# A change to a kernel

A Trainium2 kernel in raw Bass. Each change is traced through the code before it is run; then its result is given, and at the end why.

## The inputs

From the reference program:

~~~python
kernel_name = 'mk_adaln_ffn_d1_seqx_r4_9f8172'
~~~

The reference program's inputs, by name, type and shape:

~~~text
x: float32 [64, 64, 1024]
itok_B_8_3872: int32 [64]
L0_cond_log_dt: float32 [64]
L0_cond_C: float32 [64, 64, 2]
L0_cond_log_A_real: float32 [64, 64]
L0_cond_A_imag: float32 [64, 64]
L0_cond_D: float32 [64]
L0_ffn_A: float32 [64, 16, 1024]
L0_ffn_B: float32 [64, 1024, 16]
L0_ffn_Wr: float32 [64, 1024]
~~~

## The kernel

This version passes the check below. Parts that the changes do not touch are left out, as marked.

~~~python
from contextlib import ExitStack
import concourse.bass as bass
from concourse import mybir
P = 128
B, H, L = 64, 64, 1024
N = 64
E, R = 64, 16
D = L
ER = E * R
HT = P // B
TILES = H // HT
NC = L // P
NE = ER // P
EW = ER + E
HALF = 512
TOPK = 16
SCALING = 32.0 / 16
W = P + 2
FED = NC - 1
MIDDLE = 4
NS = FED * B
QUAD, PAIR = 32, 16
SWAP = [(i + PAIR) % QUAD for i in range(QUAD)]
PAD = P - 1
EXACT = 2
KROW = 2 * P
NEG = -3.0e38
F32 = mybir.dt.float32
F32R = mybir.dt.float32r
I32 = mybir.dt.int32
BF16 = mybir.dt.bfloat16
ALU = mybir.AluOpType
ACT = mybir.ActivationFunctionType
ROUND = 12582912.0
LOG2E = 1.4426950408889634
LN2_HI, LN2_LO = 0.693359375, -2.12194440e-4
INV_2PI = 0.15915494309189535
TWO_PI_1, TWO_PI_2, TWO_PI_3 = 6.28125, 0.0019350051879882812, 3.0199159819e-07
TWO_PI, PI = 6.2831850, 3.1415925
def build(nc, xt, x, length, parameters, a_t, b_t, wr_t, out):
    def rows(array, t, i):
        return bass.AP(array.tensor, t * (HT * L) + i * L, [[H * L, B], [1, L]])
    with ExitStack() as ctx:
        def sb(name, shape, dt=F32, where=ctx):
            return where.enter_context(nc.sbuf_tensor(name, shape, dt))
        def ps(name, shape):
            return ctx.enter_context(nc.psum_tensor(name, shape, F32))
        def sem(name):
            return ctx.enter_context(nc.semaphore(name))
        def in_place(name, shape):
            with ExitStack() as loaded:
                arrived = sb(name + "_in", shape, where=loaded)
            return arrived, sb(name + "_lo", shape, F32R)
        a_hi = sb("a_hi", [P, NC, EW], F32R)
        a_in, a_lo = in_place("a", [P, NC, EW])
        b_in, b_lo = in_place("b", [P, NE, D])
        xt_in = sb("xt_in", [P, HT, NC * B])
        t_hi, t_lo = sb("t_hi", [P, HT, P], F32R), sb("t_lo", [P, HT, P], F32R)
        args, turned = sb("args", [P, HT, 2, W]), sb("turned", [P, HT, 2, W])
        decay = sb("decay", [P, HT, W])
        powers = sb("powers", [P, HT, 2, W])
        out_raw = sb("out_raw", [P, HT, W])
        o_hi, o_lo = sb("o_hi", [P, HT, W], F32R), sb("o_lo", [P, HT, W], F32R)
        in_hi, in_lo = sb("in_hi", [P, HT, P], F32R), sb("in_lo", [P, HT, P], F32R)
        k_sb = sb("k_sb", [P, HT, KROW])
        z = sb("z", [P, FED, HT, B])
        swapped, part = sb("swapped", [P, HT, B]), sb("part", [P, HT, B])
        y_m = sb("y_m", [P, NC, P])
        y_hi, y_lo = sb("y_hi", [P, NC, P], F32R), sb("y_lo", [P, NC, P], F32R)
        x_in = sb("x_in", [P, D])
        g_hi, g_lo = sb("g_hi", [P, NE, P], F32R), sb("g_lo", [P, NE, P], F32R)
        hg = sb("hg", [P, D])
        mask = sb("mask", [P, NC, B], BF16)
        ident = sb("ident", [P, P])
        real = sb("real", [P, P], F32R)
        top_a, top_b = sb("top_a", [P, 8]), sb("top_b", [P, 8])
        score_sb = sb("score_sb", [P, E])
        rest_a, rest_b = sb("rest_a", [P, E]), sb("rest_b", [P, E])
        neg_max, gate_sum, gate_scale = sb("neg_max", [P, 1]), sb("gate_sum", [P, 2]), sb("gate_scale", [P, 1])
        exp_all, exp_rest, gates = sb("exp_all", [P, E]), sb("exp_rest", [P, E]), sb("gates", [P, E])
        rates, turns = sb("rates", [P, H]), sb("turns", [P, H])
# ... lines 82 to 87 left out
        with ExitStack() as early:
            def scratch(name, shape, dt=F32):
                return sb(name, shape, dt, early)
            par = scratch("par", [P, 6, H])
            len_i, len_f = scratch("len_i", [P, B], I32), scratch("len_f", [P, B])
# ... lines 93 to 110 left out
        H_PARTS = [(turn_ps[:, 0, 0:EW - 768], 768, EW - 768, ER - 768),
# ... lines 112 to 118 left out
        ENDS = [(out_ps[:, 0, :], slice(0, HALF)), (out_ps[:, 1, 0:HALF // 2], slice(HALF, HALF + HALF // 2)),
                (h_ps[:, 0, 0:HALF // 2], slice(HALF + HALF // 2, D))]
        HALVES = [(out_ps[:, half, :], slice(half * HALF, (half + 1) * HALF)) for half in range(2)]
        s_par, s_len, s_xt, s_x, s_out, s_t = (sem(n) for n in ("s_par", "s_len", "s_xt", "s_x", "s_out", "s_t"))
        s_w = [sem(f"s_w{i}") for i in range(1 + NC + NE)]
        s_iota, s_ident, s_calc, s_zeroed = sem("s_iota"), sem("s_ident"), sem("s_calc"), sem("s_zeroed")
        s_minus, s_rest_ps, s_blo, s_conv0, s_ym0 = (sem(n) for n in ("s_minus", "s_rest_ps", "s_blo", "s_conv0", "s_ym0"))
        s_mask, s_rates, s_tanh, s_turns, s_sins, s_far, s_farwave = (
            sem(n) for n in ("s_mask", "s_rates", "s_tanh", "s_turns", "s_sins", "s_far", "s_farwave"))
        s_whi, s_wlo = sem("s_whi"), sem("s_wlo")
        s_theta, s_whole, s_args, s_sine, s_decay, s_powers, s_other, s_raw = (
            sem(n) for n in ("s_theta", "s_whole", "s_args", "s_sine", "s_decay", "s_powers", "s_other", "s_raw"))
        s_ohi, s_olo, s_turned, s_inhi, s_inlo, s_kps, s_kcopy, s_kdone = (
            sem(n) for n in ("s_ohi", "s_olo", "s_turned", "s_inhi", "s_inlo", "s_kps", "s_kcopy", "s_kdone"))
        s_thi, s_tlo, s_xhi, s_xlo, s_near = (sem(n) for n in ("s_thi", "s_tlo", "s_xhi", "s_xlo", "s_near"))
        s_fed, s_first, s_swap, s_part, s_state, s_zhi, s_zlo = (
            sem(n) for n in ("s_fed", "s_first", "s_swap", "s_part", "s_state", "s_zhi", "s_zlo"))
        s_conv, s_ym, s_yhi, s_ylo = sem("s_conv"), sem("s_ym"), sem("s_yhi"), sem("s_ylo")
        s_router, s_negmax, s_rest, s_exp, s_passed, s_scale = (
            sem(n) for n in ("s_router", "s_negmax", "s_rest", "s_exp", "s_passed", "s_scale"))
        s_up, s_hg, s_turn, s_ghi, s_glo, s_down, s_o = (sem(n) for n in ("s_up", "s_hg", "s_turn", "s_ghi", "s_glo", "s_down", "s_o"))
        loads = [(wr_t, a_in[:, :, ER:EW], a_hi[:, :, ER:EW], a_lo[:, :, ER:EW])]
        loads += [(a_t[:, c, :], a_in[:, c, 0:ER], a_hi[:, c, 0:ER], a_lo[:, c, 0:ER]) for c in range(NC)]
        FIRST_B = len(loads)
        loads += [(b_t[:, c, :], b_in[:, c, :], b_hi[:, c, :], b_lo[:, c, :]) for c in range(NE)]
        EARLY = [FIRST_B + c for c in (4,)]
        MIDST = [FIRST_B + c for c in (5, 6, 7, 3, 2, 1, 0)]
        LATE = list(range(FIRST_B))
        HIGH = EARLY + MIDST + LATE
        FIRST, LOOP, END = -3, EXACT, TILES - 3
        block = ctx.enter_context(nc.Block())
        @block.sync
        def _(sp):
            def load_weights(i):
                source, arrived, _, _ = loads[i]
                sp.dma_start(arrived, source).then_inc(s_w[i], 16)
            def load_x(t):
                sp.dma_start(xt_in[:, :, :], xt[bass.ds(t, 1), :, :].rearrange("t p n -> (t p) n")).then_inc(s_xt, 16)
            def fetch_rows(t):
                for i in range(HT):
                    sp.dma_start(x_in[i * B:(i + 1) * B, :], rows(x, t, i)).then_inc(s_x, 16)
            def load_near(t):
                sp.wait_ge(s_near, t)
                sp.wait_ge(s_kdone, t + 1)
                for i in range(HT):
                    row = k_sb[i * B:i * B + 1, i, :]
                    shifted = bass.AP(row.tensor, row.offset, [[HT * KROW, 1], [1, P], [1, P]])
                    sp.dma_start(t_lo[:, i, :].bitcast(F32), shifted).then_inc(s_t, 16)
            for quad in range(P // QUAD):
                first = quad * QUAD
                sp.dma_start(par[first:first + PAIR, :, :], parameters[quad * PAIR:(quad + 1) * PAIR, :, :]).then_inc(s_par, 16)
            sp.dma_start(xt_in[:, :, :], xt[0, :, :]).then_inc(s_xt, 16)
            for i in EARLY:
                load_weights(i)
            for i in LATE[:5] + MIDST[:3] + LATE[5:] + MIDST[3:]:
                load_weights(i)
            fetch_rows(0)
            sp.wait_ge(s_near, 1)
            load_x(1)
            load_near(1)
            sp.wait_ge(s_near, 2)
            load_x(2)
            def step(t, prep=True, table=True, last=False):
                if table:
                    sp.wait_ge(s_xlo, t + 3 - EXACT)
                    load_x(t + 3)
                if prep:
                    load_near(t + 2)
                if last:
                    for n, (_, columns) in enumerate(ENDS):
                        sp.wait_ge(s_o, 2 * t + n + 1)
                        sp.dma_start(rows(out, t, 0)[:, columns], x_in[0:B, columns]).then_inc(s_out, 16)
                else:
                    sp.wait_ge(s_o, 2 * t + 2)
                    for i in range(HT):
                        sp.dma_start(rows(out, t, i), x_in[i * B:(i + 1) * B, :]).then_inc(s_out, 16)
                    sp.wait_ge(s_out, HT * (16 * t + 16))
                    fetch_rows(t + 1)
            for t in range(LOOP):
                step(t)
            with sp.Fori(LOOP, END) as t:
                step(t)
            step(TILES - 3, table=False)
            step(TILES - 2, prep=False, table=False)
            step(TILES - 1, prep=False, table=False, last=True)
            sp.wait_ge(s_out, 16 * HT * (TILES - 1 + len(ENDS)))
        @block.gpsimd
        def _(pool):
            pool.iota(row_i[:, :], pattern=[[0, 1]], base=0, channel_multiplier=1).then_inc(s_iota, 1)
            pool.iota(grid_i[:, :], pattern=[[1, W]], base=0, channel_multiplier=0).then_inc(s_iota, 1)
            pool.iota(pos_i[:, :], pattern=[[P, NC]], base=0, channel_multiplier=1).then_inc(s_iota, 1)
            pool.memset(ident[:, :], 0.0).then_inc(s_ident, 1)
            pool.wait_ge(s_ident, 1)
            pool.affine_select(out=ident[:, :], in_=ident[:, :], compare_op=ALU.not_equal, fill=1.0,
                               base=0, pattern=[[-1, P]], channel_multiplier=1).then_inc(s_ident, 1)
            pool.memset(minus_f[:, :], 0.0).then_inc(s_minus, 1)
            pool.wait_ge(s_minus, 1)
            pool.affine_select(out=minus_f[:, :], in_=minus_f[:, :], compare_op=ALU.not_equal, fill=-1.0,
                               base=0, pattern=[[-1, P]], channel_multiplier=1).then_inc(s_minus, 1)
            pool.memset(k_sb[:, :, :], 0.0).then_inc(s_zeroed, 1)
        @block.scalar
        def _(act):
            def split_weights(i):
                act.wait_ge(s_w[i], 16)
                _, arrived, hi, _ = loads[i]
                act.activation(hi, arrived, ACT.Copy).then_inc(s_whi, 1)
            def low_weights(n):
                act.wait_ge(s_rest_ps, n + 1)
                _, _, _, lo = loads[EARLY[n]]
                for half in range(2):
                    act.activation(lo[:, half * HALF:(half + 1) * HALF], turn_ps[:, half, :], ACT.Copy).then_inc(s_blo, 1)
            def theta(t):
                if not (isinstance(t, int) and t == 0):
                    act.wait_ge(s_sine, t)
                for i in range(HT):
                    turn = turns[:, bass.ds(HT * t + i, 1)]
                    act.activation(args[:, i, 0, :], grid[:, :], ACT.Identity, scale=turn, bias=phase_own[:, :]).then_inc(s_theta, 1)
                    act.activation(args[:, i, 1, :], grid[:, :], ACT.Identity, scale=turn, bias=phase_other[:, :]).then_inc(s_theta, 1)
            def sines(t):
                act.wait_ge(s_args, t + 1)
                act.activation(turned[:, :, :, :], args[:, :, :, :], ACT.Sin, scale=TWO_PI).then_inc(s_sine, 1)
            def decays(t):
                if not (isinstance(t, int) and t == 0):
                    act.wait_ge(s_powers, t)
                for i in range(HT):
                    act.activation(decay[:, i, :], grid[:, :], ACT.Exp, scale=rates[:, bass.ds(HT * t + i, 1)]).then_inc(s_decay, 1)
            def high_out(t):
                act.wait_ge(s_raw, HT * t + HT)
                act.wait_ge(s_conv, HT * t)
                act.activation(o_hi[:, :, :], out_raw[:, :, :], ACT.Copy).then_inc(s_ohi, 1)
            def high_in(t):
                act.wait_ge(s_turned, t + 1)
                act.activation(in_hi[:, :, :], in_ps, ACT.Copy).then_inc(s_inhi, 1)
            def whole_in(t, source):
                act.wait_ge(s_turned, t + 1)
                act.activation(in_whole[:, :, :], source, ACT.Copy).then_inc(s_inhi, 1)
            def copy_k(t, source=k_ps):
                act.wait_ge(s_kps, t + 1)
                if isinstance(t, int) and t == 0:
                    act.wait_ge(s_zeroed, 1)
                else:
                    act.wait_ge(s_t, HT * 16 * t)
                act.activation(k_sb[:, :, PAD:PAD + P], source, ACT.Copy).then_inc(s_kcopy, 1)
            def high_near(t):
                act.wait_ge(s_t, HT * (16 * t + 16))
                act.activation(t_hi[:, :, :], t_lo[:, :, :].bitcast(F32), ACT.Copy).then_inc(s_thi, 1)
            def high_z(t):
                act.wait_ge(s_state, HT * (FED - 1) * (t + 1))
                act.activation(z_hi[:, :, :, :], z[:, :, :, :], ACT.Copy).then_inc(s_zhi, 1)
            def high_x(t):
                act.wait_ge(s_xt, 16 * t + 16)
                act.wait_ge(s_near, t)
                act.activation(xt_hi[:, :, :], xt_in[:, :, :], ACT.Copy).then_inc(s_xhi, 1)
            def high_y(t, i):
                act.wait_ge(s_ym, HT * t + i + 1)
                act.activation(y_hi[:, :, i * B:(i + 1) * B], y_m[:, :, i * B:(i + 1) * B], ACT.Copy).then_inc(s_yhi, 1)
            for quad in range(P // QUAD):
                first = quad * QUAD + PAIR
                act.dma_start(par[first:first + PAIR, :, :], parameters[quad * PAIR:(quad + 1) * PAIR, :, :]).then_inc(s_par, 16)
            act.wait_ge(s_rates, 1)
            act.activation(tanh_half[:, :], rates[:, :], ACT.Tanh, scale=0.5).then_inc(s_tanh, 1)
            decays(0)
            act.activation(far_decay[:, :], rates[:, :], ACT.Exp, scale=float(P)).then_inc(s_farwave, 1)
            act.wait_ge(s_turns, 1)
            act.activation(sin_half[:, :], turns[:, :], ACT.Sin, scale=PI).then_inc(s_sins, 1)
            act.activation(sin_full[:, :], turns[:, :], ACT.Sin, scale=TWO_PI).then_inc(s_sins, 1)
            theta(0)
            act.dma_start(len_i[:, :], length.partition_broadcast(P)).then_inc(s_len, 16)
            split_weights(EARLY[0])
            sines(0)
            whole_in(0, in_ps)
            copy_k(0)
            act.wait_ge(s_far, 1)
            act.activation(far_sin[:, :, :], far_turn[:, :, :], ACT.Sin, scale=TWO_PI).then_inc(s_farwave, 1)
            act.wait_ge(s_kdone, 1)
            for i in range(HT):
                row = k_sb[i * B:i * B + 1, i, :]
                shifted = bass.AP(row.tensor, row.offset, [[HT * KROW, 1], [1, P], [1, P]])
                act.dma_start(t_lo[:, i, :].bitcast(F32), shifted).then_inc(s_t, 16)
            theta(1)
            low_weights(0)
            for i in MIDST[:3]:
                split_weights(i)
            sines(1)
            decays(1)
            theta(2)
            for i in MIDST[3:]:
                split_weights(i)
            def step(t, conv=True, prep=True, table=True, first=False, last_table=False):
                if first:
                    whole_in(1, in_ps_1)
                act.wait_ge(s_negmax, t + 1)
                act.activation(exp_all[:, :], score_sb[:, :], ACT.Exp, bias=neg_max[:, :]).then_inc(s_exp, 1)
                act.wait_ge(s_rest, t + 1)
                act.activation(exp_rest[:, :], rest_b[:, :], ACT.Exp, bias=neg_max[:, :]).then_inc(s_exp, 1)
                if first:
                    copy_k(1, k_ps_1)
                    for i in LATE[:2]:
                        split_weights(i)
                elif conv:
                    high_near(t + 1)
                    high_z(t + 1)
                for n, bank in enumerate((1, 0)):
                    act.wait_ge(s_turn, 2 * t + n + 1)
                    act.activation(g_hi[:, 4 * bank:4 * bank + 4, :].rearrange("p c n -> p (c n)"), turn_ps[:, bank, :],
                                   ACT.Copy).then_inc(s_ghi, 1)
                if first:
                    decays(2)
                    sines(2)
                    theta(3)
                    for i in LATE[2:]:
                        split_weights(i)
                if prep:
                    high_out(t + 2)
                    high_in(t + 2)
                if conv and not first:
                    for i in range(HT):
                        high_y(t + 1, i)
                if prep:
                    high_x(t + 2)
                    copy_k(t + 2)
                if table:
                    sines(t + 3)
                    if not last_table:
                        theta(t + 4)
                    decays(t + 3)
            step(0, first=True)
            step(1)
            with act.Fori(LOOP, END - 1) as t:
                step(t)
            step(TILES - 4, last_table=True)
            step(TILES - 3, table=False)
            step(TILES - 2, prep=False, table=False)
            step(TILES - 1, conv=False, prep=False, table=False)
            for n, (_, columns) in enumerate(ENDS):
                act.wait_ge(s_o, 2 * (TILES - 1) + n + 1)
                act.dma_start(rows(out, TILES - 1, 1)[:, columns], x_in[B:HT * B, columns]).then_inc(s_out, 16)
        @block.vector
        def _(dve):
            calc = [0]
            def link(ins):
                calc[0] += 1
                ins.then_inc(s_calc, 1)
                dve.wait_ge(s_calc, calc[0])
            def mark(ins):
                calc[0] += 1
                ins.then_inc(s_calc, 1)
                return calc[0]
            def after(count):
                dve.wait_ge(s_calc, count)
            def exp_parts(v):
                k, r, q = (tmp[i][:, :, :] for i in range(3))
                link(dve.tensor_scalar(r, v, -87.0, 88.0, ALU.max, ALU.min))
                link(dve.tensor_scalar(k, r, LOG2E, ROUND, ALU.mult, ALU.add))
                link(dve.tensor_scalar(k, k, ROUND, None, ALU.subtract))
                link(dve.scalar_tensor_tensor(out=r, in0=k, scalar=-LN2_HI, in1=r, op0=ALU.mult, op1=ALU.add))
                link(dve.scalar_tensor_tensor(out=r, in0=k, scalar=-LN2_LO, in1=r, op0=ALU.mult, op1=ALU.add))
                dve.tensor_scalar(pow_i[:, :, :], k, 8388608.0, 127.0 * 8388608.0, ALU.mult, ALU.add)
                link(dve.tensor_scalar(q, r, 1.0 / 5040, 1.0 / 720, ALU.mult, ALU.add))
                link(dve.tensor_tensor(out=q, in0=q, in1=r, op=ALU.mult))
                for coefficient in (1.0 / 120, 1.0 / 24, 1.0 / 6, 0.5, 1.0):
                    link(dve.scalar_tensor_tensor(out=q, in0=q, scalar=coefficient, in1=r, op0=ALU.add, op1=ALU.mult))
                return pow_i[:, :, :].bitcast(F32), q
            def arguments(t):
                dve.wait_ge(s_theta, 2 * HT * t + 2 * HT)
                dve.tensor_scalar(powers_tmp, args[:, :, :, :], ROUND, ROUND, ALU.add, ALU.subtract).then_inc(s_whole, 1)
                dve.wait_ge(s_whole, t + 1)
                dve.tensor_tensor(out=args[:, :, :, :], in0=args[:, :, :, :], in1=powers_tmp, op=ALU.subtract).then_inc(s_args, 1)
            def make_powers(t):
                dve.wait_ge(s_sine, t + 1)
                dve.wait_ge(s_decay, HT * t + HT)
                if isinstance(t, int) and 0 < t <= EXACT:
                    dve.wait_ge(s_inhi, t)
                dve.tensor_tensor(out=powers[:, :, :, :], in0=turned[:, :, :, :],
                                  in1=decay[:, :, :].unsqueeze(2).to_broadcast([P, HT, 2, W]), op=ALU.mult).then_inc(s_powers, 1)
            def out_factors(t):
                dve.wait_ge(s_powers, t + 1)
                if isinstance(t, int) and 0 < t <= EXACT:
                    dve.wait_ge(s_conv, HT * t)
                    dve.wait_ge(s_kps, t)
                for i in range(HT):
                    dve.tensor_scalar(out_raw[:, i, :], powers[:, i, 1, :], beta[:, bass.ds(HT * t + i, 1)], None,
                                      ALU.mult).then_inc(s_other, 1)
                for i in range(HT):
                    dve.wait_ge(s_other, HT * t + i + 1)
                    dve.scalar_tensor_tensor(out=out_raw[:, i, :], in0=powers[:, i, 0, :], scalar=alpha[:, bass.ds(HT * t + i, 1)],
                                             in1=out_raw[:, i, :], op0=ALU.mult, op1=ALU.add).then_inc(s_raw, 1)
            def low_out(t):
                dve.wait_ge(s_ohi, t + 1 - EXACT)
                dve.tensor_tensor(out=o_lo[:, :, :], in0=out_raw[:, :, :], in1=o_hi[:, :, :].bitcast(F32), op=ALU.subtract).then_inc(s_olo, 1)
            def low_in(t):
                dve.wait_ge(s_inhi, t + 1)
                dve.tensor_tensor(out=in_lo[:, :, :], in0=in_ps, in1=in_hi[:, :, :].bitcast(F32), op=ALU.subtract).then_inc(s_inlo, 1)
            def add_skip(t):
                dve.wait_ge(s_kcopy, t + 1)
                at_zero = k_sb[:, :, PAD]
                dve.tensor_tensor(out=at_zero, in0=at_zero, in1=skip[:, bass.ds(HT * t, HT)], op=ALU.add).then_inc(s_kdone, 1)
            def low_near(t):
                dve.wait_ge(s_thi, t + 1 - EXACT)
                dve.tensor_tensor(out=t_lo[:, :, :], in0=t_lo[:, :, :].bitcast(F32), in1=t_hi[:, :, :].bitcast(F32),
                                  op=ALU.subtract).then_inc(s_tlo, 1)
            def low_x(t):
                dve.wait_ge(s_xhi, t + 1 - EXACT)
                dve.tensor_tensor(out=xt_lo[:, :, :], in0=xt_in[:, :, :], in1=xt_hi[:, :, :].bitcast(F32),
                                  op=ALU.subtract).then_inc(s_xlo, 1)
            def first_states(t):
                if isinstance(t, int) and 0 < t <= EXACT:
                    dve.wait_ge(s_conv, HT * t)
                for i in range(HT):
                    dve.wait_ge(s_fed, HT * t + i + 1)
                    dve.tensor_copy(z[:, 0, i, :], conv_ps[i][:, 0:B]).then_inc(s_first, 1)
                dve.wait_ge(s_first, HT * t + HT)
            def states(t, chunks):
                n, moves = HT * t, FED - 1
                for c in chunks:
                    for i in range(HT):
                        if c > 1 and i == 0:
                            dve.wait_ge(s_state, moves * n + HT * (c - 1))
                        dve.scalar_tensor_tensor(out=part[:, i, :], in0=z[:, c - 1, i, :], scalar=step_own[:, bass.ds(n + i, 1)],
                                                 in1=conv_ps[i][:, c * B:(c + 1) * B], op0=ALU.mult, op1=ALU.add).then_inc(s_part, 1)
                    dve.stream_shuffle(swapped[:, :, :], z[:, c - 1, :, :], SWAP).then_inc(s_swap, 1)
                    dve.wait_ge(s_part, moves * n + HT * c)
                    for i in range(HT):
                        if i == 0:
                            dve.wait_ge(s_swap, moves * t + c)
                        dve.scalar_tensor_tensor(out=z[:, c, i, :], in0=swapped[:, i, :], scalar=step_other[:, bass.ds(n + i, 1)],
                                                 in1=part[:, i, :], op0=ALU.mult, op1=ALU.add).then_inc(s_state, 1)
            def low_z(t):
                dve.wait_ge(s_zhi, t + 1 - EXACT)
                dve.tensor_tensor(out=z_lo[:, :, :, :], in0=z[:, :, :, :], in1=z_hi[:, :, :, :].bitcast(F32), op=ALU.subtract).then_inc(s_zlo, 1)
            def mask_y(t, i):
                dve.wait_ge(s_conv, HT * t + i + 1)
                dve.tensor_tensor(out=y_m[:, :, i * B:(i + 1) * B], in0=conv_ps[i][:, :].rearrange("p (c b) -> p c b", b=B),
                                  in1=mask[:, :, :], op=ALU.mult).then_inc(s_ym, 1)
            def mask_first(n):
                chunks = slice(n * (NC // 2), (n + 1) * (NC // 2))
                dve.wait_ge(s_conv0 if n == 0 else s_conv, HT)
                for i in range(HT):
                    dve.tensor_tensor(out=y_m[:, chunks, i * B:(i + 1) * B], in0=conv_0[n][:, i, :, :],
                                             in1=mask[:, chunks, :], op=ALU.mult).then_inc(s_ym0 if n == 0 else s_ym, 1)
            def low_y(t, i):
                head = slice(i * B, (i + 1) * B)
                dve.wait_ge(s_yhi, HT * (t - EXACT) + i + 1)
                dve.tensor_tensor(out=y_lo[:, :, head], in0=y_m[:, :, head], in1=y_hi[:, :, head].bitcast(F32),
                                  op=ALU.subtract).then_inc(s_ylo, 1)
            def low_weights(i):
                dve.wait_ge(s_whi, HIGH.index(i) + 1)
                _, arrived, hi, lo = loads[i]
                dve.tensor_tensor(out=lo, in0=arrived, in1=hi.bitcast(F32), op=ALU.subtract).then_inc(s_wlo, 1)
# ... lines 468 to 525 left out
            fraction = mark(dve.scalar_tensor_tensor(out=fi[:, :], in0=whole[:, 0, :], scalar=-1.0, in1=whole[:, 1, :], op0=ALU.mult, op1=ALU.subtract))
            arguments(0)
            after(fraction)
            dve.tensor_tensor(out=fr[:, :], in0=fr[:, :], in1=den, op=ALU.mult)
# ... lines 530 to 561 left out
            states(0, range(4, FED))
            arguments(1)
            mask_first(1)
            for i in MIDST[:3]:
                low_weights(i)
            make_powers(1)
            out_factors(1)
            for i in MIDST[3:5]:
                low_weights(i)
            def gate(t):
                dve.wait_ge(s_up, 3 * t + 1)
# ... lines 573 to 582 left out
                dve.match_replace(out=rest_b[:, :], in_to_replace=top_b[:, :], in_values=rest_a[:, :], imm_value=NEG).then_inc(s_rest, 1)
            def gates_of(t):
                dve.wait_ge(s_exp, 2 * t + 2)
                dve.scalar_tensor_tensor(out=gates[:, :], in0=exp_all[:, :], scalar=1.0, in1=exp_rest[:, :], op0=ALU.mult,
                                         op1=ALU.subtract, accum_out=gate_sum[:, 0:1]).then_inc(s_router, 1)
                dve.wait_ge(s_router, 6 * t + 5)
            def sum_gates():
                dve.tensor_scalar(gate_sum[:, 1:2], gate_sum[:, 0:1], 1.0 / SCALING, None, ALU.mult).then_inc(s_router, 1)
            def gate_part(t, n):
                psum, c0, _, width = H_PARTS[n]
                k0, k1 = c0 // R, (c0 + width) // R
                if n:
                    dve.wait_ge(s_up, 3 * t + n + 1)
                dve.tensor_tensor(out=hg[:, c0:c0 + width].rearrange("p (e r) -> p e r", r=R),
                                  in0=psum[:, 0:width].rearrange("p (e r) -> p e r", r=R),
                                  in1=gates[:, k0:k1].unsqueeze(2).to_broadcast([P, k1 - k0, R]), op=ALU.mult).then_inc(s_hg, 1)
            def low_gated(t, n):
                bank = 1 - n
                dve.wait_ge(s_ghi, 2 * t + n + 1)
                dve.tensor_tensor(out=g_lo[:, 4 * bank:4 * bank + 4, :].rearrange("p c n -> p (c n)"), in0=turn_ps[:, bank, :],
                                  in1=g_hi[:, 4 * bank:4 * bank + 4, :].rearrange("p c n -> p (c n)").bitcast(F32),
                                  op=ALU.subtract).then_inc(s_glo, 1)
            def scale_of(t):
                dve.wait_ge(s_router, 6 * t + 6)
                dve.reciprocal(gate_scale[:, :], gate_sum[:, 1:2]).then_inc(s_scale, 1)
                dve.wait_ge(s_scale, t + 1)
                dve.wait_ge(s_x, HT * (16 * t + 16))
            def add_rows(t, n, pieces=HALVES):
                psum, columns = pieces[n]
                dve.wait_ge(s_down, 2 * t + n + 1)
                dve.scalar_tensor_tensor(out=x_in[:, columns], in0=psum, scalar=gate_scale[:, :],
                                         in1=x_in[:, columns], op0=ALU.mult, op1=ALU.add).then_inc(s_o, 1)
            def first_step():
                gate(0)
                gates_of(0)
                gate_part(0, 0)
                gate_part(0, 1)
                sum_gates()
                arguments(2)
                low_weights(MIDST[5])
                first_states(1)
                states(1, range(1, 2))
                add_skip(1)
                low_weights(MIDST[6])
                gate_part(0, 2)
                low_gated(0, 0)
                states(1, range(2, 4))
                low_gated(0, 1)
                states(1, range(4, FED))
                make_powers(2)
                out_factors(2)
                for i in range(HT):
                    mask_y(1, i)
                low_in(2)
                low_out(2)
                low_x(2)
                scale_of(0)
                add_rows(0, 0)
                arguments(3)
                add_skip(2)
                add_rows(0, 1)
            def step(t, conv=True, prep=True, table=True, weights=(), last=False):
                if conv:
                    first_states(t + 1)
                    states(t + 1, range(1, MIDDLE))
                gate(t)
                if conv:
                    states(t + 1, range(MIDDLE, FED))
                gates_of(t)
                gate_part(t, 0)
                gate_part(t, 1)
                if conv:
                    low_near(t + 1)
                    low_z(t + 1)
                sum_gates()
                gate_part(t, 2)
                if prep:
                    make_powers(t + 2)
                    out_factors(t + 2)
                low_gated(t, 0)
                low_gated(t, 1)
                if conv:
                    for i in range(HT):
                        mask_y(t + 1, i)
                if prep:
                    low_out(t + 2)
                    low_in(t + 2)
                for i in weights[:4]:
                    low_weights(i)
                if conv:
                    for i in range(HT):
                        low_y(t + 1, i)
                if prep:
                    low_x(t + 2)
                for i in weights[4:]:
                    low_weights(i)
                if table:
                    arguments(t + 3)
                scale_of(t)
                if last:
                    for n in range(len(ENDS)):
                        add_rows(t, n, ENDS)
                    return
                add_rows(t, 0)
                if prep:
                    add_skip(t + 2)
                add_rows(t, 1)
            first_step()
            step(1, weights=LATE)
            with dve.Fori(LOOP, END) as t:
                step(t)
            step(TILES - 3, table=False)
            step(TILES - 2, prep=False, table=False)
            step(TILES - 1, conv=False, prep=False, table=False, last=True)
        @block.tensor
        def _(pe):
            def whole_b(n):
                _, arrived, hi, _ = loads[EARLY[n]]
                pe.wait_ge(s_whi, n + 1)
                for half in range(2):
                    columns = slice(half * HALF, (half + 1) * HALF)
                    pe.matmul(turn_ps[:, half, :], ident[:, :], arrived[:, columns], start=True, stop=False)
                    last = pe.matmul(turn_ps[:, half, :], minus[:, :], hi[:, columns], start=False, stop=True)
                last.then_inc(s_rest_ps, 1)
            def turn_in(t, target=in_ps):
                pe.wait_ge(s_powers, t + 1)
                for i in range(HT):
                    last = pe.transpose(target[:, i, :], powers[:, i, 0, 0:P], ident[:, :])
                last.then_inc(s_turned, 1)
            def kernel_row(t):
                pe.wait_ge(s_olo, t + 1 - EXACT)
                pe.matmul(k_ps, real[:, :], o_hi[:, :, 0:P], start=True, stop=False)
                pe.matmul(k_ps, real[:, :], o_lo[:, :, 0:P], start=False, stop=True).then_inc(s_kps, 1)
            def whole_row(t, target):
                pe.wait_ge(s_raw, HT * t + HT)
                pe.matmul(target, real[:, :].bitcast(F32), out_raw[:, :, 0:P], start=True, stop=True).then_inc(s_kps, 1)
            def feed(t):
                pe.wait_ge(s_inlo, t + 1 - EXACT)
                pe.wait_ge(s_xlo, t + 1 - EXACT)
                pe.wait_ge(s_ym, HT * t)
                for i in range(HT):
                    fed = conv_ps[i][:, 0:NS]
                    pe.matmul(fed, in_hi[:, i, :], xt_hi[:, i, 0:NS], start=True, stop=False)
                    pe.matmul(fed, in_hi[:, i, :], xt_lo[:, i, 0:NS], start=False, stop=False)
                    pe.matmul(fed, in_lo[:, i, :], xt_hi[:, i, 0:NS], start=False, stop=True).then_inc(s_fed, 1)
            def whole_feed(t):
                pe.wait_ge(s_inhi, t + 1)
                pe.wait_ge(s_xt, 16 * t + 16)
                if t:
                    pe.wait_ge(s_part, HT * (FED - 1) * t)
                for i in range(HT):
                    pe.matmul(conv_ps[i][:, 0:NS], in_whole[:, i, :], xt_in[:, i, 0:NS], start=True, stop=True).then_inc(s_fed, 1)
            def near(t):
                pe.wait_ge(s_tlo, t + 1 - EXACT)
                pe.wait_ge(s_part, HT * (FED - 1) * (t + 1))
                for i in range(HT):
                    pe.matmul(conv_ps[i][:, :], t_hi[:, i, :], xt_hi[:, i, :], start=True, stop=False)
                    pe.matmul(conv_ps[i][:, :], t_hi[:, i, :], xt_lo[:, i, :], start=False, stop=False)
                    last = pe.matmul(conv_ps[i][:, :], t_lo[:, i, :], xt_hi[:, i, :], start=False, stop=False)
                last.then_inc(s_near, 1)
            def from_states(t):
                pe.wait_ge(s_zlo, t + 1 - EXACT)
                for i in range(HT):
                    later = conv_ps[i][:, B:NC * B].rearrange("p (c b) -> p c b", b=B)
                    pe.matmul(later, o_hi[:, i, 1:P + 1], z_hi[:, :, i, :], start=False, stop=False)
                    pe.matmul(later, o_hi[:, i, 1:P + 1], z_lo[:, :, i, :], start=False, stop=False)
                    pe.matmul(later, o_lo[:, i, 1:P + 1], z_hi[:, :, i, :], start=False, stop=True).then_inc(s_conv, 1)
            def whole_near_0(n):
                columns = slice(n * HALF // 2, (n + 1) * HALF // 2)
                for i in range(HT):
                    last = pe.matmul(conv_0[n][:, i, :, :], t_lo[:, i, :].bitcast(F32), xt_in[:, i, columns],
                                     start=i == 0, stop=False, skip_group_check=True)
                return last
            def whole_from_states_0(n):
                first, end = (1, NC // 2) if n == 0 else (NC // 2, NC)
                pe.wait_ge(s_state, HT * (end - 2))
                for i in range(HT):
                    later = conv_0[n][:, i, first - n * (NC // 2):, :]
                    pe.matmul(later, out_raw[:, i, 1:P + 1], z[:, first - 1:end - 1, i, :], start=False, stop=i == HT - 1,
                              skip_group_check=True).then_inc(s_conv0 if n == 0 else s_conv, 1)
            def whole_conv(t):
                pe.wait_ge(s_t, HT * (16 * t + 16))
                pe.wait_ge(s_part, HT * (FED - 1) * (t + 1))
                for i in range(HT):
                    last = pe.matmul(conv_ps[i][:, :], t_lo[:, i, :].bitcast(F32), xt_in[:, i, :], start=True, stop=False)
                last.then_inc(s_near, 1)
                pe.wait_ge(s_state, HT * (FED - 1) * (t + 1))
                for i in range(HT):
                    later = conv_ps[i][:, B:NC * B].rearrange("p (c b) -> p c b", b=B)
                    pe.matmul(later, out_raw[:, i, 1:P + 1], z[:, :, i, :], start=False, stop=True).then_inc(s_conv, 1)
            def product_high(o, hi, w_hi, w_lo, columns, order, first=False):
                for c in order:
                    for moving in (w_hi, w_lo):
                        pe.matmul(o, hi[:, c, :], moving[:, c, columns], start=first and c == order[0] and moving is w_hi, stop=False)
            def product_low(o, lo, w_hi, columns, order):
                for c in order:
                    last = pe.matmul(o, lo[:, c, :], w_hi[:, c, columns], start=False, stop=c == order[-1])
                return last
            def whole_product(n, c):
                o, c0, width, _ = H_PARTS[n]
                return pe.matmul(o, y_m[:, c, :], a_in[:, c, c0:c0 + width], start=c == 0, stop=c == NC - 1)
            def up(t, conv):
                for n, (o, c0, width, _) in enumerate(H_PARTS):
                    if n == 1 and conv:
                        pe.wait_ge(s_kcopy, t + 2)
                    product_high(o, y_hi, a_hi, a_lo, slice(c0, c0 + width), range(NC), first=True)
                    if n == 0:
                        pe.wait_ge(s_ylo, HT * (t - EXACT) + HT)
                    product_low(o, y_lo, a_hi, slice(c0, c0 + width), range(NC)).then_inc(s_up, 1)
            def turn_hg(blocks):
                for c in blocks:
                    last = pe.transpose(turn_ps[:, c // 4, (c % 4) * P:(c % 4 + 1) * P], hg[:, c * P:(c + 1) * P], ident[:, :])
                return last
            def down_high(half, order, first=False):
                product_high(out_ps[:, half, :], g_hi, b_hi, b_lo, slice(half * HALF, (half + 1) * HALF), order, first)
            def down_low(half):
                product_low(out_ps[:, half, :], g_lo, b_hi, slice(half * HALF, (half + 1) * HALF), (4, 5, 6, 7, 0, 1, 2, 3)).then_inc(s_down, 1)
            def first_step():
                pe.wait_ge(s_w[0], 16)
                pe.wait_ge(s_blo, 2 * len(EARLY))
                pe.wait_ge(s_ym0, HT)
                for c in range(NC // 2):
                    if c == 2:
                        whole_from_states_0(1)
                    pe.wait_ge(s_w[1 + c], 16)
                    for n in range(len(H_PARTS)):
                        whole_product(n, c)
                pe.wait_ge(s_ym, HT)
                for n in range(len(H_PARTS)):
                    for c in range(NC // 2, NC):
                        if n == 2 and c == NC - 2:
                            pe.wait_ge(s_hg, 2)
                            turn_hg((7, 6, 5, 4)).then_inc(s_turn, 1)
                        pe.wait_ge(s_w[1 + c], 16)
                        last = whole_product(n, c)
                    last.then_inc(s_up, 1)
                    if n == 0:
                        turn_in(1, in_ps_1)
                    if n == 1:
                        whole_feed(1)
                        whole_row(1, k_ps_1)
                pe.wait_ge(s_ghi, 1)
                pe.wait_ge(s_kcopy, 2)
                pe.wait_ge(s_wlo, 3)
                down_high(0, (4, 5, 6, 7), first=True)
                pe.wait_ge(s_hg, 3)
                turn_hg((3, 2, 1, 0)).then_inc(s_turn, 1)
                down_high(1, (4, 5, 6, 7), first=True)
                pe.wait_ge(s_ghi, 2)
                pe.wait_ge(s_wlo, len(MIDST))
                down_high(0, (0, 1, 2, 3))
                pe.wait_ge(s_glo, 2)
                down_low(0)
                whole_conv(1)
                turn_in(2)
                down_high(1, (0, 1, 2, 3))
                down_low(1)
                kernel_row(2)
                feed(2)
            def step(t, conv=True, prep=True, whole=False):
                pe.wait_ge(s_glo, 2 * t)
                if whole:
                    pe.wait_ge(s_ym, HT * t + HT)
                    pe.wait_ge(s_kcopy, t + 2)
                    for n in range(len(H_PARTS)):
                        for c in range(NC):
                            last = whole_product(n, c)
                        last.then_inc(s_up, 1)
                else:
                    pe.wait_ge(s_yhi, HT * (t - EXACT) + HT)
                    up(t, conv)
                pe.wait_ge(s_hg, 3 * t + 2)
                turn_hg((7, 6, 5, 4)).then_inc(s_turn, 1)
                if conv:
                    near(t + 1)
                pe.wait_ge(s_hg, 3 * t + 3)
                turn_hg((3, 2, 1, 0)).then_inc(s_turn, 1)
                if conv:
                    from_states(t + 1)
                if prep:
                    turn_in(t + 2)
                pe.wait_ge(s_ghi, 2 * t + 1)
                pe.wait_ge(s_o, 2 * t)
                for half in range(2):
                    down_high(half, (4, 5, 6, 7), first=True)
                pe.wait_ge(s_ghi, 2 * t + 2)
                down_high(0, (0, 1, 2, 3))
                pe.wait_ge(s_glo, 2 * t + 2)
                down_low(0)
                if prep:
                    kernel_row(t + 2)
                down_high(1, (0, 1, 2, 3))
                down_low(1)
                if prep:
                    feed(t + 2)
            def last_step(t):
# ... lines 879 to 881 left out
                for n, (o, c0, width, _) in enumerate(H_PARTS):
                    columns = slice(c0, c0 + width)
                    product_high(o, y_hi, a_hi, a_lo, columns, range(NC), first=True)
                    if n == 2:
                        pe.wait_ge(s_hg, 3 * t + 2)
# ... lines 887 to 890 left out
                for n, (o, columns) in enumerate(ENDS):
                    if n == 1:
                        pe.wait_ge(s_hg, 3 * t + 3)
                        turn_hg((3, 2, 1, 0)).then_inc(s_turn, 1)
                    product_high(o, g_hi, b_hi, b_lo, columns, (4, 5, 6, 7), first=True)
                pe.wait_ge(s_ghi, 2 * t + 2)
                for n, (o, columns) in enumerate(ENDS):
# ... lines 898 to 906 left out
            whole_b(0)
            pe.wait_ge(s_t, 16 * HT)
            whole_near_0(0)
            whole_from_states_0(0)
            whole_near_0(1).then_inc(s_near, 1)
            first_step()
            step(1, whole=True)
            pe.wait_ge(s_wlo, len(MIDST) + len(LATE))
            with pe.Fori(LOOP, END) as t:
                step(t)
            step(TILES - 3)
            step(TILES - 2, prep=False)
            last_step(TILES - 1)
def kernel(x, itok_B_8_3872, L0_cond_log_dt, L0_cond_C, L0_cond_log_A_real, L0_cond_A_imag, L0_cond_D,
# ... lines 921 to 946 left out
    args = {name: nc.dram_tensor(f"in_{name}", a.shape, mybir.dt.from_np(a.dtype), kind="ExternalInput").ap()
            for name, a in arrays.items()}
    out = nc.dram_tensor("out", (B, H, L), F32, kind="ExternalOutput").ap()
    build(nc, out=out, **args)
    result = run_bass_kernel_spmd(nc, [{f"in_{name}": a for name, a in arrays.items()}], core_ids=[0])
    return result.results[0]["out"]
~~~

## The check

Each version is built for the chip and then run in the instruction-level simulator with its race detector on. The run must end, and the outputs must be finite and agree with the reference within bounds. A version can fail by a data race, a semaphore race, a deadlock, NaN or inf, wrong values, a read of memory that it has not written, or a refusal by the build. The simulator fills memory that was never written with NaN and refuses most reads of bytes that still belong to an earlier tile.

## Change 1, to the kernel above

~~~diff
--- before.py
+++ after.py
@@ -40,6 +40,9 @@
 def build(nc, xt, x, length, parameters, a_t, b_t, wr_t, out):
     def rows(array, t, i):
         return bass.AP(array.tensor, t * (HT * L) + i * L, [[H * L, B], [1, L]])
+    def shifted_rows(i):
+        row = k_sb[i * B:i * B + 1, i, :]
+        return bass.AP(row.tensor, row.offset, [[HT * KROW, 1], [1, P], [1, P]])
     with ExitStack() as ctx:
         def sb(name, shape, dt=F32, where=ctx):
             return where.enter_context(nc.sbuf_tensor(name, shape, dt))
@@ -161,20 +164,24 @@
                 sp.wait_ge(s_near, t)
                 sp.wait_ge(s_kdone, t + 1)
                 for i in range(HT):
-                    row = k_sb[i * B:i * B + 1, i, :]
-                    shifted = bass.AP(row.tensor, row.offset, [[HT * KROW, 1], [1, P], [1, P]])
-                    sp.dma_start(t_lo[:, i, :].bitcast(F32), shifted).then_inc(s_t, 16)
+                    sp.dma_start(t_lo[:, i, :].bitcast(F32), shifted_rows(i)).then_inc(s_t, 16)
             for quad in range(P // QUAD):
                 first = quad * QUAD
                 sp.dma_start(par[first:first + PAIR, :, :], parameters[quad * PAIR:(quad + 1) * PAIR, :, :]).then_inc(s_par, 16)
             sp.dma_start(xt_in[:, :, :], xt[0, :, :]).then_inc(s_xt, 16)
             for i in EARLY:
                 load_weights(i)
-            for i in LATE[:5] + MIDST[:3] + LATE[5:] + MIDST[3:]:
+            for i in range(7):
+                load_weights(i)
+            sp.wait_ge(s_kdone, 1)
+            sp.dma_start(t_lo[:, 0, :].bitcast(F32), shifted_rows(0)).then_inc(s_t, 16)
+            for i in MIDST[:3] + LATE[7:]:
+                load_weights(i)
+            sp.wait_ge(s_near, 1)
+            load_x(1)
+            for i in MIDST[3:]:
                 load_weights(i)
             fetch_rows(0)
-            sp.wait_ge(s_near, 1)
-            load_x(1)
             load_near(1)
             sp.wait_ge(s_near, 2)
             load_x(2)
@@ -291,10 +298,7 @@
             act.wait_ge(s_far, 1)
             act.activation(far_sin[:, :, :], far_turn[:, :, :], ACT.Sin, scale=TWO_PI).then_inc(s_farwave, 1)
             act.wait_ge(s_kdone, 1)
-            for i in range(HT):
-                row = k_sb[i * B:i * B + 1, i, :]
-                shifted = bass.AP(row.tensor, row.offset, [[HT * KROW, 1], [1, P], [1, P]])
-                act.dma_start(t_lo[:, i, :].bitcast(F32), shifted).then_inc(s_t, 16)
+            act.dma_start(t_lo[:, 1, :].bitcast(F32), shifted_rows(1)).then_inc(s_t, 16)
             theta(1)
             low_weights(0)
             for i in MIDST[:3]:
@@ -630,6 +634,8 @@
                 low_gated(0, 1)
                 states(1, range(4, FED))
                 make_powers(2)
+                for i in LATE[:2]:
+                    low_weights(i)
                 out_factors(2)
                 for i in range(HT):
                     mask_y(1, i)
@@ -655,6 +661,8 @@
                     low_near(t + 1)
                     low_z(t + 1)
                 sum_gates()
+                for i in weights[:1]:
+                    low_weights(i)
                 gate_part(t, 2)
                 if prep:
                     make_powers(t + 2)
@@ -667,7 +675,7 @@
                 if prep:
                     low_out(t + 2)
                     low_in(t + 2)
-                for i in weights[:4]:
+                for i in weights[1:4]:
                     low_weights(i)
                 if conv:
                     for i in range(HT):
@@ -688,7 +696,7 @@
                     add_skip(t + 2)
                 add_rows(t, 1)
             first_step()
-            step(1, weights=LATE)
+            step(1, weights=LATE[2:])
             with dve.Fori(LOOP, END) as t:
                 step(t)
             step(TILES - 3, table=False)
~~~

### Trace

1. Hunks in order.
 - `shifted_rows(i)` is a new helper over `k_sb`, defined ahead of `k_sb`.
 - `load_near` calls it.
 - The sync prologue is reordered: loads 0..6, a wait on `s_kdone` 1, the first half of the tile-0 `t_lo` DMA on `s_t`, `MIDST[:3] + LATE[7:]`, a wait on `s_near` 1, `load_x(1)`, `MIDST[3:]`, `fetch_rows(0)`.
 - The scalar queue keeps only half 1 of that DMA.
 - Vector `first_step` gains `low_weights` for `LATE[:2]` after `make_powers(2)`.
 - Vector `step` gains `weights[:1]` before `gate_part(t, 2)`, and the later slice becomes `weights[1:4]`.
 - The call passes `LATE[2:]`. These touch `a_in`/`a_lo` and `s_wlo`.

2. Is `k_sb` bound when the helper runs? It is a local of `build`, assigned before the engine blocks call the helper, so the closure finds it. The access pattern is the removed one: one row, then 128 overlapping starts, then 128 elements. The source repeats bytes; the destination `t_lo[:, i, :]` names each element once.

3. Are all weights still loaded? `FIRST_B` = 9, `EARLY` = [13], `MIDST` = [14,15,16,12,11,10,9], `LATE` = 0..8. The new order gives 13, then 0..6, then 14, 15, 16, 7, 8, then 12, 11, 10, 9. Each load occurs once, each with its own `s_w[i]`.

4. Can the new sync waits deadlock? `s_kdone` 1 comes from `add_skip(0)`, behind `copy_k(0)`. The scalar queue before that needs `split_weights(EARLY[0])`, i.e. load 13, issued earlier, and tile 0 of `xt_in` is also already issued. `s_near` 1 comes from `whole_near_0(1)`, behind `s_t` 32 and `s_state` 4. The printed tensor lines ahead of it use no weight beyond 13. Loads 12, 11, 10, 9 are first wanted by `split_weights` after `theta(2)`, and `fetch_rows(0)` by `scale_of(0)`. No printed cycle appears. Vector lines 530 to 561 are unseen and are not guessed at.

5. Is `s_t` sound with two queues adding? The tensor engine waits for `16 * HT` = 32, the full sum of both DMAs, so neither half can stand in for the other. The Trainium skill's DMA page says only the full increment means that data landed; 32 of 32 is that. The third and fourth DMAs are in `load_near(1)`, behind `s_near` 1, which itself follows the 32. `load_x(1)` overwrites `xt_in` still behind `s_near` 1, after the last tile-0 reader. This part closes.

6. Now the moved weight splits. `in_place` allocates `a_in`, releases it and allocates `a_lo`, so `a_lo` lies on the bytes of `a_in`: `low_weights(i)` destroys the original weights of load i. Who still reads `a_in`? `whole_product(n, c)` reads `a_in[:, c, c0:c0 + width]`, and it runs both in tensor `first_step` and in `step(1, whole=True)`.

7. `LATE[:2]` = loads 0 and 1: the router columns for every c, and chunk 0. Vector reaches them after `gate_part(0, 2)`, which waited for `s_up` 3, so tile 0's products are finished. Their own wait is `s_whi` 9 and 10. ACT reaches `LATE[:2]` after `copy_k(1)`, in the same order as `HIGH`, so that wait can be met.

8. Are tile 1's products done by then? Tensor `step(1, whole=True)` waits `s_ym` at `HT * 1 + HT` = 4. `mask_first(1)` supplies 2, and the other 2 come from `mask_y(1, i)`, which stands after the added `low_weights` in the vector queue. Vector is a strict FIFO, so the overwrite of loads 0 and 1 precedes tile 1's read on every schedule. Tile 1 then multiplies by the residues `a_in - a_hi` for chunk 0 and for all router columns. The scores of tile 1 are near zero and its gates are unrelated to the true ones. That is an ordered but wrong read.

9. Next, `weights[:1]` in `step(1)`: `LATE[2]` = load 2, chunk 1 with columns 0:1024. It now stands before `gate_part(1, 2)`. Which tensor progress has vector seen? `gate(1)` waited `s_up` 4 and `gate_part(1, 1)` waited `3 * 1 + 1 + 1` = 5. That covers n = 0 and n = 1 only. `s_up` 6 is waited for inside `gate_part(1, 2)`, after the added write.

10. Does another wait order the n = 2 products first? Between are `low_near(2)` on `s_thi` 1, `low_z(2)` on `s_zhi` 1 and `sum_gates`. `high_near(2)` rests on `s_t`, whose `load_near(2)` rests on `s_near` 2 from `whole_conv(1)` and on `s_kdone` 3; `high_z(2)` rests on `s_state`. All those come from before the n = 2 products or from other engines. `low_weights(2)` itself waits `s_whi` 11, from ACT's split loop in its step 0. Nothing names `s_up` 6.

11. Do the bytes overlap? The n = 0 part starts at column 768, so the n = 2 part, whose line is left out, takes columns below 768 of every chunk. `whole_product(2, 1)` reads `a_in[:, 1, ...]` in that range, and vector writes all 1024 columns of chunk 1. The tensor read and the vector write are unordered: a data race. Earlier the first four splits followed `gate_part(1, 2)` and so `s_up` 6.

12. Remaining slices: `weights[1:4]` = loads 3, 4, 5 and `weights[4:]` = 6, 7, 8, all behind `s_up` 6. The `s_wlo` total stays 7 + 9 = 16, as tensor waits before its loop. The `s_wlo` 7 wait is still met by `MIDST` alone, since `MIDST[5]` and `MIDST[6]` precede the new splits.

13. Weighing: two faults stand. Tile 1 uses already overwritten weights (certain, but visible only when outputs are compared), and chunk 1 is overwritten with no order against the n = 2 products (missing order on every schedule, met by the race detector during the run). The race should be reported first; wrong values would follow were it missed.

Verdict before the run: it fails with a data race (chance of passing: 3 in 100).

### Result

The version read memory that it had not written, or went out of bounds.

~~~text
RuntimeError: Attempt to read data for sbuf tensor a_in (id: 7) accessed memory that's potentially conflicting with
  - a_lo (line 48, 
~~~

## Trying a fix

Step 8 found this: the refused read of `a_in` (id 7) is tile 1's `whole_product`, on bytes already `a_lo`'s; the message is cut after line 48. Steps 9 to 11's race needs mending too. Every split must follow `s_up` 6, which `gate_part(1, 2)` waits for.

~~~diff
--- before.py
+++ after.py
@@ -635,6 +635,4 @@
                 states(1, range(4, FED))
                 make_powers(2)
-                for i in LATE[:2]:
-                    low_weights(i)
                 out_factors(2)
                 for i in range(HT):
@@ -662,7 +660,7 @@
                     low_z(t + 1)
                 sum_gates()
-                for i in weights[:1]:
+                gate_part(t, 2)
+                for i in weights[:3]:
                     low_weights(i)
-                gate_part(t, 2)
                 if prep:
                     make_powers(t + 2)
@@ -676,5 +674,5 @@
                     low_out(t + 2)
                     low_in(t + 2)
-                for i in weights[1:4]:
+                for i in weights[3:6]:
                     low_weights(i)
                 if conv:
@@ -683,5 +681,5 @@
                 if prep:
                     low_x(t + 2)
-                for i in weights[4:]:
+                for i in weights[6:]:
                     low_weights(i)
                 if table:
@@ -697,5 +695,5 @@
                 add_rows(t, 1)
             first_step()
-            step(1, weights=LATE[2:])
+            step(1, weights=LATE)
             with dve.Fori(LOOP, END) as t:
                 step(t)
~~~

All nine `LATE` splits now follow `s_up` 6, behind every whole product of tile 1, and three still stand ahead of `make_powers(3)`. Their waits, `s_whi` 9 to 17, rest on ACT's step 0 only, and `s_wlo` still ends at 16. The remaining risk is the reordered sync queue, whose waits may hide a fault in left-out vector lines; its printed order shows no cycle, so a pass is likely. Chance of passing: 90 in 100.

The patched version passed the check.

The pass confirms that splits placed behind `gate_part(1, 2)` leave tile 1's reads sound; the patched version was not run on a chip. It cures both faults, but gives up the early places of loads 0, 1 and 2. "Every split must follow `s_up` 6" is too strong: load 0's columns from 1024 are read by the n = 0 part alone, so `s_up` 4 orders it, likely even before `gate_part(1, 2)`.

## Why change 1 failed

The check refuses a read of bytes that belong to another tile, and `in_place` puts `a_lo` on the bytes of `a_in`. The patched version also reads `a_in` in one `low_weights` after another has written other parts of `a_lo`, so mere sharing is not refused.

The race has its own rule: a write must be ordered after the last read of its bytes, which across engines takes a wait that covers that read. Before the change every `LATE` split stood behind `gate_part(1, 2)`, which protected both. A chip would be harmed too: by the code, tile 1 multiplies by residues (not run).

The trace in hindsight. Steps 6 to 8 reached the cause. Step 8's "an ordered but wrong read" holds. Step 13 was wrong to hold it "visible only when outputs are compared". That assumed the simulator treats the two names as plain memory, although the check's text, printed with the kernel, says otherwise.

Step 13's ranking fails on order as well. The write of load 2 follows `gate_part(1, 1)`, which waits for `s_up` 5, so `whole_product(0, 0)` of tile 1 has already run. The n = 2 race therefore could not come first.

That second fault, in steps 9 to 11, rests on printed waits and on a likely reading of the left-out `H_PARTS` line; no run showed it. The patched version does not have it: load 2 is split in `weights[:3]`, after `s_up` 6.

To carry over. When a write into a tensor that reuses another's bytes is moved earlier, find the last read under the old name. If the write is ordered before a read of the same bytes under that name, this checker refuses the read itself (as it does most such reads), before any comparison of outputs.
